# A change to a kernel

A Trainium2 kernel in raw Bass. Each change is traced through the code before it is run; then its result is given, and at the end why.

## The inputs

From the reference program:

~~~python
kernel_name = 'mk_xattn_seq_d4_seqx_r8_47b00c'
~~~

The reference program's inputs, by name, type and shape:

~~~text
x: float32 [16, 56, 256]
ctx_1024: float32 [16, 1500, 128]
pos_1xS: int32 [1, 56]
mask_BxS2_bk0: bool [16, 1500]
mask_BxS_ik0: int32 [16, 56]
L0_xattn_W_mem: float32 [256, 128]
L0_xattn_W_gate: float32 [256, 512]
L0_xattn_b_gate: float32 [256]
L0_xattn_norm_w: float32 [256]
L1_xattn_ln_q_g: float32 [256]
L1_xattn_ln_q_b: float32 [256]
L1_xattn_Wq: float32 [256, 1024]
L1_xattn_Wkv: float32 [128, 2048]
L1_xattn_Wo: float32 [1024, 256]
L1_xattn_attn_gate: float32 [1]
L1_xattn_ln_ff_g: float32 [256]
L1_xattn_ln_ff_b: float32 [256]
L1_xattn_W1: float32 [256, 1024]
L1_xattn_W2: float32 [1024, 256]
L1_xattn_ff_gate: float32 [1]
L2_xattn_ln_in_w: float32 [256]
L2_xattn_ln_post_attn_w: float32 [256]
L2_xattn_ln_post_cross_w: float32 [256]
L2_xattn_v_qkv: float32 [256, 768]
L2_xattn_l_qkv: float32 [256, 768]
L2_xattn_v_dense: float32 [256, 256]
L2_xattn_l_dense: float32 [256, 256]
L2_xattn_cq_w: float32 [256, 128]
L2_xattn_ckv_w: float32 [128, 256]
L2_xattn_cdense_w: float32 [128, 256]
L2_xattn_v_gate: float32 [256, 688]
L2_xattn_v_up: float32 [256, 688]
L2_xattn_v_down: float32 [688, 256]
L2_xattn_l_gate: float32 [256, 688]
L2_xattn_l_up: float32 [256, 688]
L2_xattn_l_down: float32 [688, 256]
L3_xattn_ln_q_g: float32 [256]
L3_xattn_ln_q_b: float32 [256]
L3_xattn_Wq: float32 [256, 1024]
L3_xattn_Wkv: float32 [128, 2048]
L3_xattn_Wo: float32 [1024, 256]
L3_xattn_attn_gate: float32 [1]
L3_xattn_ln_ff_g: float32 [256]
L3_xattn_ln_ff_b: float32 [256]
L3_xattn_W1: float32 [256, 1024]
L3_xattn_W2: float32 [1024, 256]
L3_xattn_ff_gate: float32 [1]
~~~

## The kernel

This version passes the check below. Parts that the changes do not touch are left out, as marked.

~~~python
import numpy as np
import concourse.bass as bass
from concourse import mybir
from concourse.alu_op_type import AluOpType as ALU
from contextlib import ExitStack
F32 = mybir.dt.float32
F32R = mybir.dt.float32r
BF16 = mybir.dt.bfloat16
U8 = mybir.dt.uint8
I32 = mybir.dt.int32
ACT = mybir.ActivationFunctionType
AX = mybir.AxisListType
B, S, D, C, KEYS = 16, 56, 256, 128, 1500
PAD = 64
TOKENS = B * S
# ... lines 16 to 19 left out
RT = HQ // 128
KP, KT = 125, 12
CH = 3
CHK = KEYS // CH
QUAD = 4 * S
PAIR = 2 * S
# ... lines 26 to 35 left out
HALF = B // 2
L0U = B // 2
U = B * RT
GROUPS = ((0, 2), (2, 2), (4, 3))
NG = len(GROUPS)
G = B * NG
# ... lines 42 to 52 left out
    def wait_ge(self, sem, value):
        if value > self.most.get(sem.name, 0):
            self.most[sem.name] = value
            self.e.wait_ge(sem, value)
# ... lines 57 to 71 left out
def build(nc, io, out):
    with ExitStack() as ctx:
        def sem(name):
            return ctx.enter_context(nc.semaphore(name))
        def sbuf(name, width, dt=F32, scope=ctx):
            return scope.enter_context(nc.sbuf_tensor(name, [128, width], dt))[:, :]
        psum = [ctx.enter_context(nc.psum_tensor(f"bank{i}", [128, 512], F32)) for i in range(8)]
        X = sbuf("x_nat", NT * D).rearrange("p (t d) -> p t d", t=NT)
        QO_flat = sbuf("q_and_o", B * HQ)
        QO = QO_flat.rearrange("p (b r) -> p b r", b=B)
# ... lines 82 to 114 left out
        KN_high = [sbuf(f"keys_nat_high{i}", KT * C, F32R, scope=att) for i in range(2)]
        loaded = ExitStack()
        kt_raw = [sbuf(f"ctx_T{i}", KEYS, scope=loaded) for i in range(2)]
        kn_raw = [sbuf(f"ctx_nat{i}", KT * C, scope=loaded) for i in range(2)]
        loaded.close()
        KTs = [KT_high, [sbuf(f"keys_T_low{i}", KEYS, F32R, scope=att) for i in range(2)]]
        KNs = [KN_high, [sbuf(f"keys_nat_low{i}", KT * C, F32R, scope=att) for i in range(2)]]
# ... lines 122 to 127 left out
        n_zeros = sbuf("n_zeros", CHK, BF16, scope=narrow)
# ... lines 129 to 134 left out
        CK = [sbuf(f"n_keys{i}", KEYS, scope=narrow) for i in range(2)]
        KT2 = [sbuf(f"n_ctx_T{i}", KEYS, scope=narrow) for i in (1, 0)][::-1]
        CV = [x.rearrange("p (k c) -> p k c", k=KT) for x in
              [sbuf(f"n_values{i}", KT * C, scope=narrow) for i in range(2)] + [QO_flat[:, 12672:12672 + KT * C]]]
        narrow.close()
        def w3(lo, k, n):
            return W[:, lo:lo + k * n].rearrange("p (k n) -> p k n", k=k)
# ... lines 142 to 150 left out
        w_mem = L0W[:, 0:2 * C].rearrange("p (k c) -> p k c", k=2)
# ... lines 152 to 156 left out
        kn0 = [QO_flat[:, 4 * KEYS + i * KT * C:4 * KEYS + (i + 1) * KT * C] for i in range(4)]
        at0 = 4 * KEYS + 4 * KT * C
        q0T_flat = QO_flat[:, at0:at0 + B * PAD]
        q0T = q0T_flat.rearrange("p (b q) -> p b q", b=B)
        mcT = QO_flat[:, at0 + B * PAD:at0 + B * PAD + TOKENS]
        mc_nat = A[:, 8 * TOKENS:8 * TOKENS + NT * D].rearrange("p (t d) -> p t d", t=NT)
        fused = A[:, 10 * TOKENS:10 * TOKENS + NT * D].rearrange("p (t d) -> p t d", t=NT)
        g_wq, g_wkT = w3(0, 2, INNER), w3(2048, 8, C)
# ... lines 165 to 172 left out
        wcq, wck, wcv, wcd = w3(8960, 2, C), value_w[:, 0:C], value_w[:, C:2 * C], value_w[:, 2 * C:2 * C + D]
# ... lines 174 to 176 left out
        VB = QO_flat[:, 4096:8192].rearrange("p (b j c) -> p b j c", b=B, j=8)
        KB = [QO_flat[:, at:at + 4 * HALF_ROWS].rearrange("p (b k n) -> p b k n", b=2, k=2)
              for at in (8192, 8192 + 4 * HALF_ROWS)]
        SS_flat = [QO_flat[:, at:at + 1024] for at in (11776, 12800)]
# ... lines 181 to 183 left out
        ST = [A[:, at:at + 1024].rearrange("p (j r) -> p j r", j=8) for at in (2048, 3072)]
        OT = A[:, 4096:4096 + 2 * TOKENS].rearrange("p (k n) -> p k n", k=2)
        cqT = QO_flat[:, 4 * KT * QUAD:4 * KT * QUAD + B * S]
        cxT = QO_flat[:, 4 * KT * QUAD + B * S:4 * KT * QUAD + 2 * B * S]
        HT = A.rearrange("p (x n) -> p x n", x=12)
# ... lines 189 to 223 left out
        s_n_own, s_n_sum, s_n_out, s_n_zero = sem("s_n_own"), sem("s_n_sum"), sem("s_n_out"), sem("s_n_zero")
        s_n_rrc = sem("s_n_recip_rows_out")
# ... lines 226 to 334 left out
        def bank(i):
            return psum[i % 8]
# ... lines 337 to 348 left out
        def dve_rows(e, on, n, h):
            ts = tiles_of(h)
            on.wait_ge(*n.stat[TILES[h][-1]])
            src, eps, scale = ((mean_var[:, ts, 1], 1e-5, 1.0) if n.kind == "layer"
                               else (st[:, 3, ts], 1e-6, 1.0 / D))
            e.tensor_scalar(st[:, 0, ts], src, scale, eps, ALU.mult, ALU.add).then_inc(s_row, 1)
# ... lines 355 to 374 left out
        def dve_norm_out(e, on, n, h):
            for i, dst, width, k in turned(n, h):
                on.wait_ge(*prod.made[i])
                e.tensor_scalar(dst, bank(i)[:, 0:width], vec(n.g, k), None, ALU.mult).then_inc(s_emptied_dve, 1)
# ... lines 379 to 387 left out
        def act_norm_out(e, on, n, h):
            for i, dst, width, k in turned(n, h):
                on.wait_ge(*prod.made[i])
                e.activation(dst, bank(i)[:, 0:width], ACT.Identity, scale=vec(n.g, k),
# ... lines 392 to 417 left out
        def empty(e, on, i, me, dst, src, scale):
# ... lines 419 to 421 left out
            if me == "act":
                e.activation(dst, src, ACT.Copy, scale=scale).then_inc(s_emptied_act, 1)
            else:
                e.tensor_scalar(dst, src, scale, None, ALU.mult).then_inc(s_emptied_dve, 1)
# ... lines 426 to 443 left out
        ctx_rows = io["ctx"].rearrange("b (p k) c -> b p (k c)", p=KP)
        def sp_l0_keysT(e, on):
            for b in range(B):
# ... lines 447 to 449 left out
        def act_l0_keys(e, on, u):
            for b in (2 * u, 2 * u + 1):
                if u >= 2:
                    on.wait_ge(s_pv, u - 1)
                for lo, hi in ((0, 112), (112, KP)):
                    e.dma_start(kn0[b % 4][lo:hi, :], ctx_rows[b, lo:hi, :]).then_inc(s_l0_kn[b % 4], 16)
        def pe_l0(e, on):
            for s in range(L0U + 2):
                if s < L0U:
                    for c in range(CH):
                        for n in range(2):
# ... lines 461 to 463 left out
                            x = e.matmul(psum[c][64 * n:64 * n + 64, 0:CHK], q0T_flat[:, PAD * b:PAD * b + PAD],
                                         kt0[b % 4][:, c * CHK:(c + 1) * CHK], start=True, stop=True)
                        x.then_inc(s_sc, 1)
                if s >= 2:
# ... lines 468 to 471 left out
                    for n in range(2):
                        b = 2 * u + n
                        on.wait_ge(s_l0_kn[b % 4], 32 * (b // 4 + 1))
                        for k in range(KT):
                            x = e.matmul(psum[6 + u % 2][:, PAD * n:PAD * n + PAD],
                                         kn0[b % 4][0:KP, k * C:(k + 1) * C],
                                         l0_p_T[u % 2][0:KP, k, PAD * n:PAD * n + PAD],
                                         start=(k == 0), stop=(k == KT - 1))
                    x.then_inc(s_pv, 1)
                if 1 <= s <= L0U:
                    u = s - 1
                    on.wait_ge(s_l0_norm, 2 * u + 2)
                    for c in range(CH):
# ... lines 485 to 488 left out
                        for k in range(4):
                            x = e.transpose(psum[3 + c][0:KP, 128 * k:128 * k + 128],
                                            l0_scores[u % 2][:, (4 * c + k) * KP:(4 * c + k + 1) * KP], ident)
                        x.then_inc(s_tr, 1)
            join(e, on, J["l0"])
        def l0_evacuate(e, on, u, c, done):
            on.wait_ge(s_tr, 3 * u + c + 1)
            on.wait_ge(s_pv, u - 1)
            dst = l0_p_T[u % 2][0:KP, 4 * c:4 * c + 4, 0:128]
            src = psum[3 + c][0:KP, :].rearrange("p (k r) -> p k r", k=4)
            x = e.copy(dst, src) if c < 2 else e.tensor_copy(dst, src)
# ... lines 500 to 514 left out
        def dve_l0(e, on):
            for s in range(L0U + 2):
                if s < L0U:
                    for c in range(CH):
# ... lines 519 to 521 left out
                        e.tensor_tensor_reduce(
                            out=l0_scores[s % 2][:, c * CHK:(c + 1) * CHK], in0=psum[c][:, 0:CHK],
                            in1=l0_zeros[:, c * CHK:(c + 1) * CHK], scale=1.0, scalar=-BIG,
# ... lines 525 to 528 left out
                if s >= 2:
                    u = s - 2
                    on.wait_ge(s_pv, u + 1)
                    e.tensor_copy(mcT[:, PAIR * u:PAIR * u + PAIR].rearrange("p (b q) -> p b q", b=2),
                                  psum[6 + u % 2][:, 0:128].rearrange("p (b q) -> p b q", b=2)[:, :, 0:S]
# ... lines 534 to 632 left out
        def pe_queries(e, on, g):
            norm_out(on, g.q_norm, 0)
            on.wait_ge(s_w[f"l{g.l}a"], 48)
            for kind, *at in g.order:
                if kind == "turn":
                    pe_transposes(e, on, g.q_norm, 1)
                elif kind == "q":
                    j, half = at
# ... lines 641 to 648 left out
                else:
                    j, half, hh = at
# ... lines 651 to 657 left out
        def out_queries(e, on, g, me):
            for kind, *at in g.order:
# ... lines 660 to 662 left out
                elif kind == "q":
                    j, half = at
                    i = g.q[j, half]
                    empty(e, on, i, me, tokens(qT, j, half), bank(i)[:, 0:HALF * S], DH ** -0.5)
                else:
                    j, half, hh = at
# ... lines 669 to 671 left out
        class Cross:
            def __init__(self, n):
                self.n = n
                self.u0, self.g0, self.b0 = n * U, n * G, n * B
# ... lines 676 to 711 left out
            def keysT(self, b, c):
                return s_kt, 2 * (self.n * (B - 1) * CH + (b - 1) * CH + c + 1)
            def keys(self, b, c):
                return s_kn, 2 * (self.n * (B - 1) * CH + (b - 1) * CH + c + 1)
# ... lines 716 to 730 left out
        def sp_cross(e, on, x, first):
# ... lines 732 to 735 left out
            def keys(b):
                if b >= 2:
                    on.wait_ge(*x.sums((b - 1) * NG - 1))
                for lo, hi in ((0, 112), (112, KP)):
                    e.dma_start(kn_raw[b % 2][lo:hi, :], ctx_rows[b, lo:hi, :]).then_inc(s_knl[b % 2], 16)
# ... lines 741 to 747 left out
            else:
                mask(1)
                for b in range(2, B):
                    mask(b), keysT(b), keys(b)
        def pe_cross(e, on, x):
            def scores(u):
                g, b = group_of(u), u // RT
                lo = column(u)
                on.wait_ge(*(x.q(g) if g else x.first(FIRST_Q)))
                for c in range(CH):
# ... lines 758 to 760 left out
                    cols = slice(c * CHK, (c + 1) * CHK)
                    for n, (i, j) in enumerate(((0, 0), (0, 1), (1, 0))):
                        m = e.matmul(psum[c][:, 0:CHK], QSs[i][g % 2][:, lo:lo + 128],
                                     KTs[j][b % 2][:, cols], start=(n == 0), stop=(n == 2))
                    m.then_inc(s_sc, 1)
            def sums(g, part, of):
# ... lines 767 to 769 left out
                for k in range(KT * part // of, KT * (part + 1) // of):
                    cols = slice(k * C, (k + 1) * C)
                    on.wait_ge(*(x.keys(b, k // 4) if b else x.first(FIRST_KN[k // 4])))
                    on.wait_ge(*x.low(us[-1], k // 4))
                    for n, (i, j) in enumerate(((0, 0), (0, 1), (1, 0))):
                        m = e.matmul(psum[6 + g % 2][:, cols_g], KNs[i][b % 2][0:KP, cols],
                                     PTs[j][g % 2][0:KP, k, cols_g], start=(k == 0 and n == 0),
# ... lines 777 to 779 left out
            def transposes(u):
                on.wait_ge(*x.exp(u))
                for c in range(CH):
                    if u:
                        on.wait_ge(*x.low(u - 1, c))
                    for k in range(4):
                        m = e.transpose(psum[3 + c][0:KP, 128 * k:128 * k + 128],
                                        SB[u % 2][:, (4 * c + k) * KP:(4 * c + k + 1) * KP], ident)
                    m.then_inc(s_tr, 1)
            def spread(g):
# ... lines 790 to 792 left out
                for i, u in enumerate(us):
                    on.wait_ge(*x.recip(u))
                    m = e.transpose(psum[6 + g % 2][:, 128 * i:128 * i + 128],
# ... lines 796 to 806 left out
        def act_cross(e, on, x):
            def first_high(k, dst, src, sem, value):
                on.wait_ge(sem, value)
                e.copy(dst, src).then_inc(s_fh, 1)
            def keysT(c):
                cols = slice(c * CHK, (c + 1) * CHK)
# ... lines 813 to 816 left out
            for c in range(CH):
                cols = slice(4 * c * C, 4 * (c + 1) * C)
                first_high(FIRST_KN[c], KNs[0][0][0:KP, cols], kn_raw[0][0:KP, cols],
                           *x.keys_loaded(0))
            for s in range(U + 1):
                u = s - 1
                if u >= 0:
                    g = group_of(u)
                    lo = column(u)
                    if g >= 2:
                        on.wait_ge(*x.sums(g - 2))
                    for c in range(CH):
                        on.wait_ge(*x.transposed(u, c))
                        e.copy(PTs[0][g % 2][0:KP, 4 * c:4 * c + 4, lo:lo + 128],
                               psum[3 + c][0:KP, :].rearrange("p (k r) -> p k r", k=4)).then_inc(s_eh, 1)
                    if units_of(g)[-1] == u:
# ... lines 833 to 836 left out
                        e.copy(inverse[g % 2][:, 0:n], psum[6 + g % 2][:, 0:n]).then_inc(s_in, 1)
# ... lines 838 to 841 left out
        def dve_cross(e, on, x):
            def first_low(k, dst, src, high):
                on.wait_ge(*x.first_high(k))
                e.tensor_tensor(dst, src, high.bitcast(F32), ALU.subtract).then_inc(s_fl, 1)
            def keysT(c):
                cols = slice(c * CHK, (c + 1) * CHK)
# ... lines 848 to 851 left out
            for c in range(CH):
                cols = slice(4 * c * C, 4 * (c + 1) * C)
                first_low(FIRST_KN[c], KNs[1][0][0:KP, cols], kn_raw[0][0:KP, cols],
                          KNs[0][0][0:KP, cols])
            def maxima(u):
# ... lines 857 to 862 left out
                for c in range(CH):
                    on.wait_ge(*x.scores(u, c))
                    e.tensor_tensor_reduce(
                        out=SB[u % 2][:, c * CHK:(c + 1) * CHK], in0=psum[c][:, 0:CHK],
                        in1=mb[:, c * CHK:(c + 1) * CHK], scale=1.0, scalar=-BIG,
# ... lines 868 to 870 left out
            def o_out(g):
                us, b = units_of(g), g // NG
                lo, n = 128 * (us[0] % RT), 128 * len(us)
                acc = psum[6 + g % 2]
                on.wait_ge(*x.sums(g))
                on.wait_ge(*x.inverse(g))
                e.tensor_tensor(QO[:, b, lo:lo + n], acc[:, 0:n], inverse[g % 2][:, 0:n], ALU.mult).then_inc(s_ov, 1)
            for s in range(U + 4):
# ... lines 879 to 889 left out
                if 0 <= u < U:
                    g = group_of(u)
                    lo = column(u)
                    for c in range(CH):
                        high = PTs[0][g % 2][0:KP, 4 * c:4 * c + 4, lo:lo + 128]
                        low = PTs[1][g % 2][0:KP, 4 * c:4 * c + 4, lo:lo + 128]
                        on.wait_ge(*x.high(u, c))
                        e.tensor_tensor(low, psum[3 + c][0:KP, :].rearrange("p (k r) -> p k r", k=4),
                                        high.bitcast(F32), ALU.subtract).then_inc(s_el, 1)
        def pool_cross(e, on, x):
            def cut(high, low, src, sem, value, moving=False):
                if moving:
                    e.tensor_copy(high, src).then_inc(sem, 1)
                else:
                    e.tensor_scalar(high, src, 1.0, 1.0, ALU.mult, ALU.mult).then_inc(sem, 1)
                on.wait_ge(sem, value - 1)
                e.tensor_tensor(low, src, high.bitcast(F32), ALU.subtract).then_inc(sem, 1)
            def keysT(b, c):
                cols = slice(c * CHK, (c + 1) * CHK)
# ... lines 909 to 913 left out
            def keys(b, c):
                cols = slice(4 * c * C, 4 * (c + 1) * C)
# ... lines 916 to 918 left out
                cut(KNs[0][b % 2][0:KP, cols], KNs[1][b % 2][0:KP, cols], kn_raw[b % 2][0:KP, cols],
                    *x.keys(b, c))
            def q(g):
                us = units_of(g)
                lo, n = 128 * (us[0] % RT), 128 * len(us)
                if g >= 2:
                    on.wait_ge(*x.scores(units_of(g - 2)[-1], 2))
                cut(QSs[0][g % 2][:, 0:n], QSs[1][g % 2][:, 0:n], QO[:, g // NG, lo:lo + n], *x.q(g), moving=True)
# ... lines 927 to 932 left out
            for s in range(U):
# ... lines 934 to 936 left out
                if b + 1 < B:
                    if 0 < j <= CH:
                        keysT(b + 1, j - 1)
                    elif j > CH:
# ... lines 941 to 1042 left out
        def sp_l2a(e, on):
# ... lines 1044 to 1046 left out
            e.dma_start(value_w[:, 0:2 * C], io["L2_ckv_w"]).then_inc(w, 16)
            e.dma_start(wcd, io["L2_cdense_w"]).then_inc(w, 16)
        def dve_flags(e, on, i):
# ... lines 1050 to 1057 left out
            e.tensor_scalar(onehot[0:S, :].rearrange("p (b q) -> p b q", b=B),
                            posf[0:S, :].rearrange("p (o q) -> p o q", o=1).to_broadcast([S, B, S]),
# ... lines 1060 to 1077 left out
        PAIRS = B // 2
        FRONT = NT + 4
        def front_bank(k):
            return psum[(in_norm.parts[0][0, 0] + k) % 8]
        F_DENSE, F_QK, F_TURN, F_VAL, F_SCORES, F_WEIGHTS = 0, 1, 2, 3, 4, 6
        def pe_front(e, on):
# ... lines 1084 to 1093 left out
            def values(p):
                on.wait_ge(s_sco, p - 2)
                on.wait_ge(s_val_out, 4 * p)
                for b in range(2):
                    at = PAIR * p + S * b
                    for k in range(4):
                        wv = wqkv[:, k, 2 * D:3 * D].rearrange("p (j h c) -> p h j c", h=2, c=HD2)
                        for hh in range(2):
                            x = e.matmul(front_bank(F_VAL)[64 * hh:64 * hh + S, 128 * b:128 * b + 128],
                                         XT[:, k, at:at + S], wv[:, hh], start=(k == 0), stop=(k == 3))
# ... lines 1104 to 1111 left out
            def scores(p):
# ... lines 1113 to 1117 left out
                for k in range(2):
                    for b in range(2):
                        at = PAIR * p + S * b
                        x = e.matmul(front_bank(F_SCORES + k)[64 * b:64 * b + 64, 0:HALF_ROWS],
                                     QKT[:, k, at:at + 64], KB[p % 2][:, b, k, :], start=True, stop=True)
# ... lines 1123 to 1130 left out
            def sums(p):
# ... lines 1132 to 1134 left out
                for b in range(2):
                    for j in range(8):
                        at = 64 * (2 * (j // 4) + b)
                        x = e.matmul(front_bank(F_VAL)[32 * (j % 4):32 * (j % 4) + 32, at:at + S],
# ... lines 1139 to 1225 left out
        def dve_front(e, on):
            on.wait_ge(s_back, 4)
            qk = front_bank(F_QK)[:, :].rearrange("p (h c) -> p h c", c=HD2)
            def turn_table(t, lo, n):
                return rope[:, t, lo:lo + n].rearrange("p (o c) -> p o c", o=1).to_broadcast([128, 32, n])
            def rotate(t):
                on.wait_ge(s_qk, t + 1)
                on.wait_ge(s_turned, t - 1)
                e.tensor_tensor(rotA[t % 2].rearrange("p (h c) -> p h c", c=HD2), qk, turn_table(t, 0, HD2),
                                ALU.mult).then_inc(s_rot, 1)
                for d in range(2):
                    e.tensor_tensor(
                        rotB[t % 2].rearrange("p (h c) -> p h c", c=HD2)[:, :, 8 * d:8 * d + 8],
                        qk[:, :, 8 - 8 * d:16 - 8 * d],
                        turn_table(t, HD2 + 8 * d, 8),
                        ALU.mult).then_inc(s_rot, 1)
            def shift(t):
                rows = SS[t % 2][:, :, 0:S]
                on.wait_ge(s_ssc, t + 1)
                on.wait_ge(s_stp, t - 1)
                for k in range(2):
                    e.tensor_tensor(
                        SS[t % 2][:, 8 * k:8 * k + 8, 0:S],
                        front_bank(F_SCORES + k)[:, 0:HALF_ROWS].rearrange("p (h q) -> p h q", h=8),
                        causal.rearrange("p (o q) -> p o q", o=1).to_broadcast([128, 8, S]),
                        ALU.add).then_inc(s_s1, 1)
                on.wait_ge(s_s1, 4 * t + 2)
                e.tensor_reduce(self_st[:, t % 2, 0, :], rows, AX.X, ALU.max).then_inc(s_s1, 1)
                on.wait_ge(s_s1, 4 * t + 3)
                e.tensor_tensor(rows, rows, self_spread(self_st[:, t % 2, 0, :]), ALU.subtract).then_inc(s_s1, 1)
            def normalise(t):
                rows = SS[t % 2][:, :, 0:S]
                on.wait_ge(s_se, t + 1)
                e.tensor_reduce(self_st[:, t % 2, 1, :], rows, AX.X, ALU.add).then_inc(s_s2, 1)
                on.wait_ge(s_s2, 3 * t + 1)
                e.reciprocal(self_st[:, t % 2, 2, :], self_st[:, t % 2, 1, :]).then_inc(s_s2, 1)
                on.wait_ge(s_s2, 3 * t + 2)
                e.tensor_tensor(rows, rows, self_spread(self_st[:, t % 2, 2, :]), ALU.mult).then_inc(s_s2, 1)
            def residual(t):
                on.wait_ge(s_den, t + 1)
                for m in range(2):
                    on.wait_ge(s_res, 2 * t + m)
                    e.scalar_tensor_tensor(X[:, t, :], front_bank(F_DENSE)[:, D * m:D * m + D], expert[:, m, t:t + 1],
                                           X[:, t, :], ALU.mult, ALU.add).then_inc(s_res, 1)
                on.wait_ge(s_res, 2 * t + 2)
                dve_stats(e, on, cross_norm, t)
            for s in range(FRONT):
                if 2 <= s < PAIRS + 2:
                    normalise(s - 2)
                if s < NT:
                    rotate(s)
                if s == 0:
                    dve_norm_out(e, on, in_norm, 1)
                if 1 <= s <= PAIRS:
                    shift(s - 1)
                if s == PAIRS + 1:
                    dve_rows(e, on, cross_norm, 0)
                    dve_norm_out(e, on, cross_norm, 0)
                if s >= 4:
                    residual(s - 4)
            dve_rows(e, on, cross_norm, 1)
            for half, i in enumerate(cq_prod):
                if half:
                    dve_norm_out(e, on, cross_norm, 1)
                empty(e, on, i, "dve", cqT[:, HALF * S * half:HALF * S * (half + 1)], bank(i)[:, 0:HALF * S],
                      CHD ** -0.5)
            join(e, on, J["l2q"])
        def pool_front(e, on):
            for s in range(PAIRS + 1):
                if s:
                    p = s - 1
                    on.wait_ge(s_turned_out, min(p + 1, NT))
                    on.wait_ge(s_ssc, p - 1)
                    for k in range(2):
                        for b in range(2):
                            at = PAIR * p + S * b
                            e.tensor_tensor(
                                KB[p % 2][:, b, k, :].rearrange("p (h q) -> p h q", h=8),
                                QKT[:, 2 + k, at:at + S].rearrange("p (o q) -> p o q", o=1).to_broadcast([128, 8, S]),
                                head16.rearrange("p (h o) -> p h o", o=1).to_broadcast([128, 8, S]),
                                ALU.mult).then_inc(s_sq, 1)
                if s < NT:
                    on.wait_ge(s_rot, 3 * s + 3)
                    e.tensor_tensor(rotA[s % 2], rotA[s % 2], rotB[s % 2], ALU.add).then_inc(s_rot_sum, 1)
            join(e, on, J["l2q"])
# ... lines 1311 to 1317 stand in the diff
            return s_n_sc, 4 * s + r + 1
        def n_maximum(s, r):
            return s_n_mx, 4 * s + r + 1
        def n_exp(quad, r):
            return s_n_ex, 4 * quad + r + 1
        def n_filled(quad, t):
            return s_n_tr, 12 * quad + t + 1
        def n_fill_out(quad, t):
            return (s_n_pd, 3 * quad + t // 4 + 1) if t % 4 == 3 else (s_n_pa, 9 * quad + t - t // 4 + 1)
        def n_fills(on, quad, upto):
            last = [t for t in range(upto + 1) if t % 4 == 3]
            if last:
                on.wait_ge(*n_fill_out(quad, last[-1]))
            on.wait_ge(*n_fill_out(quad, upto - 1 if upto % 4 == 3 else upto))
        def n_unit(quad, r):
            return n_scores[(4 * quad + r) % 10]
        def n_fills_of(s):
            return (s - 4) // 3, range(4 * ((s - 4) % 3), 4 * ((s - 4) % 3) + 4)
        def n_sums_of(s):
            return ((s - 10) // 6, 4 * ((s - 10) % 6)) if s >= 10 and (s - 10) % 6 < 3 else (B, 0)
        def n_products_of(s):
            b, j = s // 6 + 1, s % 6
            return [(b, 2 * j - 2), (b, 2 * j - 1)] if 1 <= j <= 3 and b < B else []
        def sp_narrow(e, on):
            for b in range(B):
                if b == 1:
                    on.wait_ge(s_join, ENGINES * J["l2q"])
                if b >= 2:
                    on.wait_ge(s_n_prod, 6 * (b - 1))
# ... lines 1347 to 1363 stand in the diff
                b, hh, c = s // 6, s % 6 // 3, s % 3
                on.wait_ge(s_n_q, b + 1)
                on.wait_ge(*n_prod_out(b, c))
                for r in range(4):
                    if s:
                        on.wait_ge(*n_maximum(s - 1, r))
                    else:
                        on.wait_ge(*n_prod_out(0, r))
                    rows = slice(32 * r, 32 * r + 32)
                    e.matmul(psum[r][0:PAIR, 0:CHK], n_q[b % 2][rows, PAIR * hh:PAIR * hh + PAIR],
                             CK[b % 2][rows, c * CHK:(c + 1) * CHK], start=True, stop=True).then_inc(s_n_sc, 1)
            def fill(quad, t):
                r, x = t // 3, t % 3
                on.wait_ge(*n_exp(quad, r))
                ahead = 12 * quad + t - 2
                if ahead >= 0:
                    on.wait_ge(*n_fill_out(ahead // 12, ahead % 12))
                else:
                    on.wait_ge(*n_prod_out(0, 4 + t))
                for k in range(4):
                    at = (4 * x + k) * KP
                    m = e.transpose(psum[4 + t % 2][0:KP, PAIR * k:PAIR * k + PAIR],
                                    n_unit(quad, r)[0:PAIR, at:at + KP], ident[0:PAIR, 0:PAIR])
                m.then_inc(s_n_tr, 1)
            def sums(b, lo):
# ... lines 1389 to 1395 stand in the diff
                        m = e.matmul(psum[6][32 * r:32 * r + 32, 0:QUAD], CV[b % 3][0:KP, k, 32 * r:32 * r + 32],
                                     n_p_T[b % 2][0:KP, r, k, :], start=(k == 0), stop=(k == KT - 1))
                if lo + 2 == KT:
# ... lines 1399 to 1405 stand in the diff
                on.wait_ge(s_n_rtc, b + 1)
                for i in range(2):
                    m = e.matmul(psum[7][:, 384:384 + S], pick[0:8, i, :], n_rcT[0:8, i * S:i * S + S],
                                 start=(i == 0), stop=(i == 1))
                m.then_inc(s_n_rr, 1)
            on.wait_ge(s_w["l2a"], 48)
            for i in range(6):
                product(0, i)
            for s in range(SLOTS + 7):
                quad, ts = n_fills_of(s)
                made, (b, lo) = n_products_of(s), n_sums_of(s)
                if s < SLOTS:
                    scores(s)
                for half in range(2):
                    if 0 <= quad < QUADS:
                        fill(quad, ts[2 * half])
                        fill(quad, ts[2 * half + 1])
                    if made:
                        product(*made[half])
                    if b < B:
                        sums(b, lo + 2 * half)
                if 10 <= s and (s - 10) % 6 == 0 and b < B:
                    recip_T(b)
# ... lines 1429 to 1445 stand in the diff
                e.tensor_copy(dst, src).then_inc(s_n_prod_dve, 1)
        def n_fill(e, on, quad, t):
            b, hh, r, x = quad // 2, quad % 2, t // 3, t % 3
            on.wait_ge(*n_filled(quad, t))
            if b >= 2:
                on.wait_ge(s_n_pv, b - 1)
            dst = n_p_T[b % 2][0:KP, r, 4 * x:4 * x + 4, PAIR * hh:PAIR * hh + PAIR]
            src = psum[4 + t % 2][0:KP, 0:4 * PAIR].rearrange("p (k n) -> p k n", k=4)
            if t % 4 == 3:
                e.tensor_copy(dst, src).then_inc(s_n_pd, 1)
            else:
                e.copy(dst, src).then_inc(s_n_pa, 1)
        def act_narrow(e, on):
            def exp(quad, r):
                on.wait_ge(s_n_nx, quad + 1)
                if quad >= 2:
                    on.wait_ge(s_n_rc, quad - 1)
                unit = n_unit(quad, r)[0:PAIR]
                e.activation(unit, unit, ACT.Exp, bias=n_st[0:PAIR, quad % 2, r, 3:4],
                             accum_out=n_st[0:PAIR, quad % 2, r, 4:5]).then_inc(s_n_ex, 1)
            for i in (1, 3, 5):
                n_product_out(e, on, 0, i)
            for s in range(SLOTS + 7):
                done = s // 3 - 1
                quad, ts = n_fills_of(s)
                if 0 <= done < QUADS:
                    exp(done, (0, 2, 3)[s % 3])
                if 0 <= quad < QUADS:
                    for t in ts[0:3]:
                        n_fill(e, on, quad, t)
                if 0 <= done < QUADS and s % 3 == 0:
                    exp(done, 1)
                for b, i in n_products_of(s)[1:]:
                    n_product_out(e, on, b, i)
                b, lo = n_sums_of(s)
                if b < B and lo == 0:
                    on.wait_ge(s_n_rt, b + 1)
                    on.wait_ge(s_n_rr, b)
                    e.copy(n_rcT[0:8, :], psum[7][0:8, 0:PAIR]).then_inc(s_n_rtc, 1)
        def dve_narrow(e, on):
            def maxima(s):
                quad, c = s // 3, s % 3
                for r in range(4):
                    on.wait_ge(*n_scored(s, r))
                    n = 4 * quad + r - 10
                    if n >= 0:
                        on.wait_ge(*n_filled(n // 4, 3 * (n % 4) + 2))
                    if quad >= 2:
                        on.wait_ge(*n_exp(quad - 2, 3))
                    e.tensor_tensor_reduce(
                        out=n_unit(quad, r)[0:PAIR, c * CHK:(c + 1) * CHK], in0=psum[r][0:PAIR, 0:CHK],
                        in1=n_zeros[0:PAIR, :], scale=1.0, scalar=-BIG, op0=ALU.add, op1=ALU.max,
                        accum_out=n_st[0:PAIR, quad % 2, r, c:c + 1]).then_inc(s_n_mx, 1)
                if c == 2:
                    on.wait_ge(*n_maximum(s, 3))
                    e.tensor_reduce(n_st[0:PAIR, quad % 2, :, 3], n_st[0:PAIR, quad % 2, :, 0:3], AX.X, ALU.max,
                                    negate=True).then_inc(s_n_nx, 1)
            def recip(quad):
                b, hh = quad // 2, quad % 2
                on.wait_ge(*n_exp(quad, 3))
                if b >= 2:
                    on.wait_ge(s_n_rt, b - 1)
                e.reciprocal(n_rc[0:PAIR, b % 2, 4 * hh:4 * hh + 4], n_st[0:PAIR, quad % 2, :, 4]).then_inc(s_n_rc, 1)
            def output(b):
                on.wait_ge(s_n_pv, b + 1)
                own = n_own.rearrange("p (h q) -> p h q", h=4)
                e.tensor_tensor(own, psum[6][:, 0:QUAD].rearrange("p (h q) -> p h q", h=4),
                                head4.rearrange("p (h o) -> p h o", o=1).to_broadcast([128, 4, S]),
                                ALU.mult).then_inc(s_n_own, 1)
                on.wait_ge(s_n_own, b + 1)
                e.tensor_reduce(n_sum, n_own.rearrange("p (h q) -> p q h", h=4), AX.X, ALU.add).then_inc(s_n_sum, 1)
                on.wait_ge(s_n_sum, b + 1)
                e.tensor_tensor(cxT[:, S * b:S * b + S], n_rows, n_sum, ALU.mult).then_inc(s_n_out, 1)
            on.wait_ge(s_n_zero, 1)
            for i in (0, 2, 4):
                n_product_out(e, on, 0, i)
            for s in range(SLOTS + 7):
# ... lines 1523 to 1528 stand in the diff
                    n_product_out(e, on, b, i)
                if 0 <= quad < QUADS:
                    n_fill(e, on, quad, ts[3])
                b, lo = n_sums_of(s)
                if b < B and lo == 8:
# ... lines 1534 to 1541 stand in the diff
            for b in range(B):
                if b >= 2:
                    on.wait_ge(*n_scored(6 * (b - 1) - 1, 3))
                e.tensor_tensor(
                    n_q[b % 2].rearrange("p (h q) -> p h q", h=4),
                    cqT[:, S * b:S * b + S].rearrange("p (o q) -> p o q", o=1).to_broadcast([128, 4, S]),
                    head4.rearrange("p (h o) -> p h o", o=1).to_broadcast([128, 4, S]), ALU.mult).then_inc(s_n_q, 1)
        def sp_l2b(e, on):
            on.wait_ge(s_join, ENGINES * J["l2"])
            w = s_w["l2b"]
            for m, x in enumerate("vl"):
                for n, name in enumerate(("gate", "up")):
                    at = 4 * m + 2 * n
                    e.dma_start(wgu[:, at:at + 2, :],
                                io[f"L2_{x}_{name}"].rearrange("(k p) n -> p k n", p=128)).then_inc(w, 16)
                e.dma_start(wdown[:, 6 * m:6 * m + 5, :],
                            io[f"L2_{x}_down"][0:640, :].rearrange("(k p) n -> p k n", p=128)).then_inc(w, 16)
                e.dma_start(wdown[0:II - 640, 6 * m + 5, :], io[f"L2_{x}_down"][640:II, :]).then_inc(w, 16)
        def pe_l2post(e, on):
            for t, i in enumerate(cd_prod):
                bank_free(on, i)
                e.matmul(bank(i)[:, 0:D], cxT[:, 128 * t:128 * t + 128], wcd, start=True,
                         stop=True).then_inc(s_made, 1)
            pe_transposes(e, on, post_norm, 0)
        def act_l2post(e, on):
            for h in range(2):
                act_masked_rows(e, on, post_norm, h)
        def dve_l2post(e, on):
            for h in range(2):
                dve_residual(e, on, cd_prod, None, post_norm, TILES[h])
                dve_rows(e, on, post_norm, h)
            dve_norm_out(e, on, post_norm, 0)
        def pe_mlp(e, on):
            norm_out(on, post_norm, 0)
            on.wait_ge(s_w["l2b"], 128)
            for kind, *at in gu_order:
                if kind == "turn":
                    pe_transposes(e, on, post_norm, 1)
                    continue
                m, n, half = at
                i0, rows = IT[n]
                if half:
                    norm_out(on, post_norm, 1)
                for a, name in enumerate(("gate", "up")):
                    i = gu_prod[name, m, n, half]
                    bank_free(on, i)
                    for k in range(2):
                        x = e.matmul(bank(i)[0:rows, 0:HALF * S], wgu[:, 4 * m + 2 * a + k, i0:i0 + rows],
                                     tokens(XT, 2 * m + k, half), start=(k == 0), stop=(k == 1))
                    x.then_inc(s_made, 1)
            last = len(IT) - 1
            for t, i in enumerate(dn_prod):
                if t == NT - 1:
                    pe_transposes(e, on, g3.q_norm, 0)
                for half in halves(t):
                    on.wait_ge(*prod.emptied[gu_prod["up", 1, last, half]])
                bank_free(on, i)
                for m in range(2):
                    for n, (_, rows) in enumerate(IT):
                        x = e.matmul(bank(i)[:, 0:D], HT[0:rows, 6 * m + n, 128 * t:128 * t + 128],
                                     wdown[0:rows, 6 * m + n, :], start=(m == 0 and n == 0),
                                     stop=(m == 1 and n == last))
                x.then_inc(s_made, 1)
        def act_mlp(e, on):
            for kind, *at in gu_order:
                if kind == "gu":
                    m, n, half = at
                    rows = IT[n][1]
                    i = gu_prod["gate", m, n, half]
                    on.wait_ge(*prod.made[i])
                    e.activation(tokens(HT[0:rows], 6 * m + n, half), bank(i)[0:rows, 0:HALF * S],
                                 ACT.Silu).then_inc(s_emptied_act, 1)
            act_root(e, on, g3.q_norm.var, 0)
            act_norm_out(e, on, g3.q_norm, 0)
            act_root(e, on, g3.q_norm.var, 1)
        def dve_mlp(e, on):
            for kind, *at in gu_order:
                if kind == "turn":
                    dve_norm_out(e, on, post_norm, 1)
                    continue
                m, n, half = at
                rows = IT[n][1]
                i = gu_prod["up", m, n, half]
                dst = tokens(HT[0:rows], 6 * m + n, half)
                on.wait_ge(*prod.made[i])
                on.wait_ge(*prod.emptied[gu_prod["gate", m, n, half]])
                e.tensor_tensor(dst, bank(i)[0:rows, 0:HALF * S], dst, ALU.mult).then_inc(s_emptied_dve, 1)
# ... lines 1629 to 1743 left out
def kernel(**inputs):
# ... lines 1745 to 1747 left out
    key_order = np.arange(KEYS).reshape(KP, KT).T.reshape(-1)
    types = np.zeros((B, S, 2), np.int32)
# ... lines 1750 to 1795 left out
    return np.ascontiguousarray(o.swapaxes(0, 1).reshape(B, S, D))
~~~

## The check

Each version is built for the chip and then run in the instruction-level simulator with its race detector on. The run must end, and the outputs must be finite and agree with the reference within bounds. A version can fail by a data race, a semaphore race, a deadlock, NaN or inf, wrong values, a read of memory that it has not written, or a refusal by the build. The simulator fills memory that was never written with NaN and refuses most reads of bytes that still belong to an earlier tile. The race detector takes semaphore waits and drains, with what follows from them, as order. Queue order serves between TensorE's matmuls and transposes, except in the row-tile case below; on another engine it does not order a compute instruction's write after an earlier compute instruction's read, whatever the distance. It also counts as data races, when nothing orders them, two engines on one PSUM bank and 32-partition quadrant, reads included; two matmuls from different row tiles of one tiling mode into one bank and quadrant; and two Pool instructions in which different Q7 cores both read or both write the same 16 partitions, the cores being counted from each operand's start partition. A wait on an engine's compute instruction covers its earlier compute instructions. Most reads of SBUF or PSUM bytes last written under another tensor's name are refused, padding included.

## Change 1, to the kernel above

~~~diff
--- before.py
+++ after.py
@@ -1311,7 +1311,7 @@
         SLOTS = 6 * B
         QUADS = 2 * B
         def n_prod_bank(b, i):
-            return psum[i] if b == 0 else psum[7]
+            return psum[i] if b == 0 else psum[7 - i % 2]
         def n_prod_out(b, i):
             return (s_n_prod_act, 3 * b + i // 2 + 1) if i % 2 else (s_n_prod_dve, 3 * b + i // 2 + 1)
         def n_scored(s, r):
@@ -1347,17 +1347,22 @@
                 e.dma_start(KT2[b % 2], io["ctxT"][b]).then_inc(s_n_ctx[b % 2], 16)
         def pe_narrow(e, on):
             def product(b, i):
-                bank7 = n_prod_bank(b, i)
+                at_bank = n_prod_bank(b, i)
                 on.wait_ge(s_n_ctx[b % 2], 16 * (b // 2 + 1))
-                if b >= 1:
-                    on.wait_ge(*(n_prod_out(b, i - 1) if i else n_prod_out(b - 1, 5)))
-                    on.wait_ge(s_n_rrc, b - 2)
+                if b >= 1 and i >= 2:
+                    on.wait_ge(*n_prod_out(b, i - 2))
+                elif b >= 2:
+                    on.wait_ge(*n_prod_out(b - 1, 4 + i))
+                    if i == 0:
+                        on.wait_ge(s_n_rrc, b - 2)
+                    else:
+                        on.wait_ge(s_n_own, b - 2)
                 if i < 3:
-                    m = e.matmul(bank7[:, 0:CHK], wck, KT2[b % 2][:, i * CHK:(i + 1) * CHK], start=True, stop=True)
+                    m = e.matmul(at_bank[:, 0:CHK], wck, KT2[b % 2][:, i * CHK:(i + 1) * CHK], start=True, stop=True)
                 else:
                     for k in range(4):
                         at = (4 * (i - 3) + k) * KP
-                        m = e.matmul(bank7[0:KP, C * k:C * k + C], KT2[b % 2][:, at:at + KP], wcv,
+                        m = e.matmul(at_bank[0:KP, C * k:C * k + C], KT2[b % 2][:, at:at + KP], wcv,
                                      start=True, stop=True)
                 m.then_inc(s_n_prod, 1)
             def scores(s):
@@ -1389,7 +1394,8 @@
                 n_fills(on, 2 * b, 11)
                 n_fills(on, 2 * b + 1, 11)
                 on.wait_ge(*n_prod_out(b, 3 + lo // 4))
-                if b and lo == 0:
+                if lo == 0:
+                    on.wait_ge(*n_prod_out(min(b + 2, B - 1), 5))
                     on.wait_ge(s_n_own, b)
                 for k in range(lo, lo + 2):
                     for r in range(4):
@@ -1399,7 +1405,7 @@
                     m.then_inc(s_n_pv, 1)
             def recip_T(b):
                 on.wait_ge(s_n_rc, 2 * b + 2)
-                on.wait_ge(*n_prod_out(min(b + 2, B - 1), 5))
+                on.wait_ge(*n_prod_out(min(b + 2, B - 1), 4))
                 e.transpose(psum[7][0:8, 0:PAIR], n_rc[0:PAIR, b % 2, :],
                             ident[0:PAIR, 0:PAIR]).then_inc(s_n_rt, 1)
             def recip_rows(b):
@@ -1429,17 +1435,17 @@
                 if 10 <= s and (s - 10) % 6 == 1 and b < B:
                     recip_rows(b)
         def n_product_out(e, on, b, i):
-            bank7 = n_prod_bank(b, i)
+            at_bank = n_prod_bank(b, i)
             on.wait_ge(s_n_prod, 6 * b + i + 1)
             if i < 3:
                 if b >= 2:
                     on.wait_ge(*n_scored(6 * (b - 1) - 1, 3))
-                dst, src = CK[b % 2][:, i * CHK:(i + 1) * CHK], bank7[:, 0:CHK]
+                dst, src = CK[b % 2][:, i * CHK:(i + 1) * CHK], at_bank[:, 0:CHK]
             else:
                 if b >= 3:
                     on.wait_ge(s_n_pv, b - 2)
                 dst = CV[b % 3][0:KP, 4 * (i - 3):4 * (i - 2), :]
-                src = bank7[0:KP, :].rearrange("p (k c) -> p k c", k=4)
+                src = at_bank[0:KP, :].rearrange("p (k c) -> p k c", k=4)
             if i % 2:
                 e.copy(dst, src).then_inc(s_n_prod_act, 1)
             else:
@@ -1523,6 +1529,8 @@
                 quad, ts = n_fills_of(s)
                 if s % 3 == 0 and 0 <= s // 3 - 2 < QUADS:
                     recip(s // 3 - 2)
+                if s >= 13 and (s - 13) % 6 == 0:
+                    output((s - 13) // 6)
                 if s < SLOTS:
                     maxima(s)
                 for b, i in n_products_of(s)[0:1]:
@@ -1534,8 +1542,6 @@
                     on.wait_ge(s_n_rr, b + 1)
                     on.wait_ge(s_n_out, b)
                     e.tensor_copy(n_rows, psum[7][:, 384:384 + S]).then_inc(s_n_rrc, 1)
-                if s >= 13 and (s - 13) % 6 == 0:
-                    output((s - 13) // 6)
             output(B - 1)
         def pool_narrow(e, on):
             e.memset(n_zeros, 0.0).then_inc(s_n_zero, 1)
~~~

### Trace

1. Hunks in order.
 - `n_prod_bank`: for b >= 1, even i stays on bank 7 and odd i moves to bank 6.
 - `product`: waits become `n_prod_out(b, i - 2)` for i >= 2. For b >= 2, i = 0 or 1, they become `n_prod_out(b - 1, 4 + i)` plus `s_n_rrc` (i = 0) or `s_n_own` (i = 1) at b-2.
 - `sums`: the lo == 0 guard adds `n_prod_out(min(b + 2, B - 1), 5)`.
 - `recip_T`: waits for product 4 in place of 5.
 - `n_product_out`: a rename only.
 - `dve_narrow`: `output` moves from the end of slot s = 6b+13 to before `maxima(s)`.

2. Slot map, B = 16, SLOTS = 96, s in 0..102. Products of b are issued at slots 6b-5, 6b-4, 6b-3. `sums(b)` is at 6b+10..6b+12, `recip_T(b)` at 6b+10, `recip_rows(b)` at 6b+11, `output(b)` at 6b+13. Products of b+2 therefore occupy 6b+7..6b+9, just before `sums(b)`, and products of b+3 start at 6b+13, just after it. In s % 6 terms products are at 1, 2, 3 and sums at 4, 5, 0, so no product with `start=True` falls inside an open accumulation in bank 6.

3. Who empties what? `n_products_of` gives (2j-2, 2j-1). DVE takes `[0:1]`, the even one; ACT takes `[1:]`, the odd one. Hence bank 7 products are read only by DVE and bank 6 products only by ACT. `n_prod_out` picks `s_n_prod_act` for odd i and `s_n_prod_dve` for even i, each incremented by one engine, so no other increment can meet the wait.

4. Product over product in one bank. (b,2) waits for (b,0), (b,3) for (b,1), (b,4) for (b,2), (b,5) for (b,3); (b,0) waits for (b-1,4) and (b,1) for (b-1,5). Each is the previous reader of the same bank.

5. b = 1, i = 0 and 1 take neither branch. Is the first write of banks 7 and 6 unordered with the front phase? `product` waits `s_n_ctx[1]` at 16, and `sp_narrow` issues KT2[1] only after `s_join` reaches `ENGINES * J["l2q"]`. The front's engines, including DVE's `join` after emptying `cq_prod`, come before that. Batch 0 uses banks 0..5, so no narrow reader of 6 or 7 precedes.

6. Bank 6: can product (b,1) overwrite a sum that DVE still has to read? The latest sum before it is b-3, read by `output(b-3)`, whose first instruction raises `s_n_own` to b-2. The wait is `on.wait_ge(s_n_own, b - 2)`. For b = 3 it is 1, output(0). For b = 2 it is 0, and no sum has been issued (sums(0) is at slot 10, product (2,1) at 7). The reduce and multiply in `output` do not touch PSUM. Closed.

7. Bank 6 the other way: `sums(b, 0)` waits for (b+2,5), ACT's last read; a wait on ACT's later copy covers 1 and 3. It also waits `s_n_own` >= b for the previous sum. For b = 14 and 15 the product wait is (15,5), the last product of all. With sums' two halves in one slot, the guard stands at the first lo only, and no product intervenes until 6b+13.

8. Bank 7: `recip_T(b)` at columns 0:112 overlaps even products. Its wait for (b+2,4) covers 0 and 2 on DVE. What of DVE's earlier read of columns 384:440, `n_rows` for b-1, for b = 14 or 15 where no later product carried the `s_n_rrc` wait? `recip_T(14)` waits `s_n_rc` >= 30, incremented by `recip(29)` at DVE slot 93. `n_rows` of b = 13 is copied at slot 90, earlier on DVE, hence covered. For 15, slot 99 against 96.

9. ACT's read of bank 7, `n_rcT`, precedes `recip_rows` through `s_n_rtc`, and then `s_n_rr` and `s_n_rrc`. Product (b,0) waits `s_n_rrc` >= b-2, the copy of b-3, which implies ACT's read too. At slot 6b-5 the copy (slot 6b-6) is already queued.

10. The PSUM page of the Trainium skill makes any two engines on one bank and quadrant a collision, reads included. Steps 4 to 9 order PE, ACT and DVE pairs on each bank; DVE on 7 and ACT on 6 in parallel are different banks.

11. Accumulation bits: by that page, `first_mm` clears the bank only over the quadrants written. Each r writes one quadrant, 32r..32r+31, with start at k = 0, so products leaving bits set in bank 6 are cleared per quadrant. Values do not mix.

12. Could the moved `output(b)` deadlock? It waits `s_n_pv` >= b+1, from PE slot 6b+12. PE there needs `n_maximum(6b+11)`, earlier fills, and the sums waits: (b+2,5) from ACT slot 6b+9, and own b from DVE slot 6b+7. None needs DVE slot 6b+13. PE slot 6b+13 runs `scores` on maxima of slot 6b+12, then product (b+3,1) waits own b+1, which DVE provides at the head of its slot 6b+13 without needing that slot's PE work.

13. ACT slot 6b+9 before (b+2,5): exp needs maxima of slot 6b+8 and `s_n_rc` >= 2b+1, from DVE slot 6b+6. CV needs `s_n_pv` >= b, from sums(b-1). All are earlier.

14. Same-engine hazards of the moved `output`. `n_rows` is copied at slot 6b+12, still ahead; the wait `s_n_own` >= b+1, a later DVE instruction, covers its write before the cxT multiply reads it. Rewriting `n_sum` after the last multiply's read is covered by `on.wait_ge(s_n_out, b)` at the copy. Rewriting `n_own` follows the `s_n_sum` wait of the previous output. The last in-loop trip is s = 97, b = 14; `output(15)` stays after the loop.

15. Removed waits: chaining i-1 also ordered CK and CV evacuations, but `scores` waits `n_prod_out(b, c)` and `sums` waits `n_prod_out(b, 3 + lo // 4)` directly. KT2 reload waits `s_n_prod`. `recip_T` dropping product 5 leaves ACT's read on bank 6 only.

16. After the last slot, banks 6 and 7 are left as before: output(15) on DVE, and ACT's (15,5) read precedes sums(15). The printed lines do not show the phase hand-over itself, and the change does not alter its last accesses.

17. Weighing: no fault found. The riskiest access is product (b,1) writing bank 6 against `output(b-3)`; `on.wait_ge(s_n_own, b - 2)` closes it. The forecast is a pass.

Verdict before the run: it passes the check (chance of passing: 91 in 100).

### Result

The version passed the check. It also gave the right result on a Trainium2 chip.

## Why change 1 passed

A near version deadlocked:

~~~text
DeadlockException: Deadlock detected!
simulate(): machine quiescent with 64 timeline(s) still parked — deadlock:
  core 0 I-1041: parked on SemWait { wait: SyncWait { sync_type: semaphore, id: 186, ant_name: Some("s_n_scores"), wait_mode: sem_ge_imm, wait_value: Some(48), wait_reg: None }, receive_overhead_ns: 35 }
  core 0 I-12265: parked on SemWait { wait: SyncWait { sync_type: semaphore, id: 198, ant_name: Some("s_n_own"), wait_mode: sem_ge_imm, wait_value: Some(1), wait_reg: None }, receive_overhead_ns: 29 }
[cut]
~~~

From that version to this one:

~~~diff
--- before.py
+++ after.py
@@ -1357,5 +1357,5 @@
                         on.wait_ge(s_n_rrc, b - 2)
                     else:
-                        on.wait_ge(s_n_own, b - 1)
+                        on.wait_ge(s_n_own, b - 2)
                 if i < 3:
                     m = e.matmul(at_bank[:, 0:CHK], wck, KT2[b % 2][:, i * CHK:(i + 1) * CHK], start=True, stop=True)
~~~

The easiest place to break is bank 6, which now holds the odd products as well as the sums. `product(b, 1)` uses `start=True` there, so it must follow DVE's read of the latest sum, but it must not wait for a sum issued later on the same TensorE queue. From the code, `sums(b)` runs at slots 6b+10 to 6b+12 and the first products of b at 6b-5. The latest earlier sum is b-3, whose read raises `s_n_own` to b-2. `on.wait_ge(s_n_own, b - 2)` asks for exactly that. The `product` waits on i-2 and the `sums` wait on `n_prod_out(min(b + 2, B - 1), 5)` order ACT's reads.

The near version asked for b-1. For b = 2, at slot 7, that is 1: `output(0)`, which waits for `s_n_pv` from `sums(0)`, which begins three slots later on the same queue and raises it at slot 12. The message shows a wait on `s_n_own` for 1, likely this product on TensorE. The parked wait on `s_n_scores` for 48 is 4·11+3+1, likely Pool's `n_q` for b = 3, behind the stopped queue. The rule comes from the code and the message: a queue cannot wait for what its own later instructions must first cause.

That two engines on one bank and quadrant must be ordered comes from the skill's PSUM page. The chip's right result is reported separately from the simulator's pass.

The trace in hindsight. The forecast was right. Step 6 decided it: the recount of sum b-3, value 1 for b = 3 and 0 for b = 2, is exactly the line on which the near version differs. Steps 12 and 13 followed the waits of the slots by hand and found no cycle, and the completed run agrees. The result also settles that no race was reported in steps 7 to 9, where bank 6 and bank 7 change hands, nor on the DVE tiles of step 14. Step 16 rested on left-out lines for the hand-over to the next phase; the pass covers it for this version.

To carry over. When a PSUM bank gains a second user, compute from the slot schedule which earlier use last held it, and check that each new semaphore value asks for that use's reader and for none issued later on the waiting queue.
